# A change to a kernel

A Trainium2 kernel in raw Bass for eight cores. Each change is traced through the code before it is run; then its result is given, and at the end why.

## The inputs

From the reference program:

~~~python
kernel_name = 'mk_conv_seq_d1_conv_nchw256_fca91c'
_drawn_inputs = setup_inputs
def setup_inputs(seed: int = 0):
    np.random.seed(seed)
    _w = jnp.asarray
    def _rec_inputs():
        import jax
        import jax.numpy as jnp
        _gk = jax.random.key(seed)
        x = -0.0002091 + 1 * jax.random.normal(jax.random.fold_in(_gk, 1), (32, 256, 56, 56), jnp.float32)
        return x
    x = _rec_inputs()
    def _L0_conv_setup():
        import jax, jax.numpy as jnp
        import numpy as np
        N, C, H, W = (32, 256, 56, 56)
        COUT = 256
        E = 4
        D = 64
        EPS = 1e-05
        def _batchnorm(x, scale, bias):
            m = jnp.mean(x, axis=(0, 2, 3), keepdims=True)
            v = jnp.var(x, axis=(0, 2, 3), keepdims=True)
            xn = (x - m) * jax.lax.rsqrt(v + EPS)
            return xn * scale[None, :, None, None] + bias[None, :, None, None]
        key = jax.random.key(seed)
        ks = jax.random.split(key, 8)
        x = jax.random.normal(ks[0], (N, C, H, W), dtype=jnp.float32)
        dw_w = jax.random.normal(ks[1], (C, 1, 3, 3), dtype=jnp.float32) * 0.1
        bn1_scale = jnp.ones((C,), jnp.float32)
        bn1_bias = jnp.zeros((C,), jnp.float32)
        proj_w = jax.random.normal(ks[2], (D, C), dtype=jnp.float32) * 0.05
        proj_b = jnp.zeros((D,), jnp.float32)
        prototypes = jax.random.normal(ks[3], (E, D), dtype=jnp.float32) * 0.02
        gamma = jnp.array(1.0, jnp.float32)
        expert_w = jax.random.normal(ks[4], (E, COUT, C), dtype=jnp.float32) * 0.05
        bn2_scale = jnp.ones((COUT,), jnp.float32)
        bn2_bias = jnp.zeros((COUT,), jnp.float32)
        return {'x': x, 'dw_w': dw_w, 'bn1_scale': bn1_scale, 'bn1_bias': bn1_bias, 'proj_w': proj_w, 'proj_b': proj_b, 'prototypes': prototypes, 'gamma': gamma, 'expert_w': expert_w, 'bn2_scale': bn2_scale, 'bn2_bias': bn2_bias}
    _L0_conv_all = _L0_conv_setup()
    _L0_conv_in = {k: v for k, v in _L0_conv_all.items() if k in ('dw_w', 'bn1_scale', 'bn1_bias', 'proj_w', 'proj_b', 'prototypes', 'gamma', 'expert_w', 'bn2_scale', 'bn2_bias', )}
    del _L0_conv_all
    return {
        "x": x,
        "L0_conv_dw_w": _L0_conv_in["dw_w"],
        "L0_conv_bn1_scale": _L0_conv_in["bn1_scale"],
        "L0_conv_bn1_bias": _L0_conv_in["bn1_bias"],
        "L0_conv_proj_w": _L0_conv_in["proj_w"],
        "L0_conv_proj_b": _L0_conv_in["proj_b"],
        "L0_conv_prototypes": _L0_conv_in["prototypes"],
        "L0_conv_gamma": _L0_conv_in["gamma"],
        "L0_conv_expert_w": _L0_conv_in["expert_w"],
        "L0_conv_bn2_scale": _L0_conv_in["bn2_scale"],
        "L0_conv_bn2_bias": _L0_conv_in["bn2_bias"],
    }
def setup_inputs(seed=0):
    import zlib
    import numpy as np
    out = dict(_drawn_inputs(seed))
    spreads = {'L0_conv_bn1_scale': (1.0, 0.2),
     'L0_conv_bn1_bias': (0.0, 0.1),
     'L0_conv_proj_b': (0.0, 0.676),
     'L0_conv_bn2_scale': (1.0, 0.2),
     'L0_conv_bn2_bias': (0.0, 0.1)}
    factors = {}
    for name, (base, spread) in spreads.items():
        noise = np.random.default_rng([zlib.crc32(name.encode()), seed]).standard_normal(out[name].shape)
        drawn = base * np.exp(spread * noise) if base else spread * noise
        out[name] = jnp.asarray(drawn.astype(out[name].dtype))
    for name, factor in factors.items():
        out[name] = (out[name] * factor).astype(out[name].dtype)
    return out
~~~

## The kernel

This version passes the check below. Parts that the changes do not touch are left out, as marked.

~~~python
from contextlib import ExitStack
import numpy as np
import concourse.bass as bass
from concourse import mybir
fp32 = mybir.dt.float32
bf16 = mybir.dt.bfloat16
ALU = mybir.AluOpType
ACT = mybir.ActivationFunctionType
AX = mybir.AxisListType
N, C, H, W = 32, 256, 56, 56
E, D, COUT = 4, 64, 256
EPS = 1e-5
CORES = 8
OWN = COUT // CORES
P = 128
G = C // P
PIX = N * H * W
TAPS = 9
SIDE = 8
POS = SIDE * SIDE
HALO = 2
GRID = H // SIDE
GRID_ROW = GRID * N
COLS = GRID * GRID_ROW
DOWN = COLS - GRID_ROW
SUB = COLS // 4
PAIRS = C // 2
X_SLOTS, STAGE_SLOTS = 4, 4
BANK = 512
TOP = [(r, c) for c in reversed(range(SIDE)) for r in range(HALO)]
LEFT = [(r, c) for c in range(HALO) for r in range(HALO, SIDE)]
INNER = [(r, c) for r in range(HALO, SIDE) for c in range(HALO, SIDE)]
QUAD = P // 4
BASE = TOP + LEFT + INNER
SOURCE = BASE[:QUAD]
BELOW_AT, BASE_AT, BESIDE_AT = 0, QUAD, 3 * QUAD
CORNER_FROM, CORNER_AT, CORNER_STEP = len(TOP) - 4, QUAD // 2, 4
UNUSED = (-1, -1)
WINDOW = [(r + SIDE, c) for r, c in TOP] + [UNUSED] * (QUAD - CORNER_AT) + BASE + [(r, c + SIDE) for r, c in SOURCE]
for _i, (_r, _c) in enumerate(TOP[CORNER_FROM:]):
    WINDOW[CORNER_AT + _i * CORNER_STEP] = (_r + SIDE, _c + SIDE)
LAST_ROW = slice(BELOW_AT, BELOW_AT + len(TOP), 2)
LAST_COL = slice(SOURCE.index((0, 0)), SOURCE.index((SIDE - 1, 0)) + 1)
BESIDE_LAST_COL = slice(BESIDE_AT + LAST_COL.start, BESIDE_AT + LAST_COL.stop)
CORNER_LAST_ROW = slice(WINDOW.index((SIDE, SIDE + 1)), QUAD, 2 * CORNER_STEP)
CORNER_LAST_COL = slice(WINDOW.index((SIDE, SIDE)), QUAD, CORNER_STEP)
LAST_COL_ROWS = [r for r, c in SOURCE[LAST_COL]] + [r for r, c in WINDOW[CORNER_LAST_COL]]
_USED = [w for w in WINDOW if w != UNUSED and max(w) < SIDE + HALO]
# ... lines 49 to 52 left out
TERMS = 3
ROW_GROUPS = 4
GROUP_ROWS = TERMS * TAPS
PLACE = POS // ROW_GROUPS * P
BLOCK_PAIRS = 8
BLOCK_CH = 2 * BLOCK_PAIRS
BLOCKS = PAIRS // BLOCK_PAIRS
AT_ONCE = 16
PARTS = POS // AT_ONCE
OF_GROUP = AT_ONCE // ROW_GROUPS
PART_COLS = OF_GROUP * BLOCK_CH
AHEAD = 2
PART_PAIRS = [i for i in range(BLOCK_PAIRS) if i % 3][:PARTS]
PREPARE_AT = 4
KEPT = 192
KEPT_FIRST = 88
SENT = COLS - KEPT
ALL_TILES = PIX // P
SENT_TILES = POS * SENT // P
TILES = 8
TILES_OF = [2, 6] + [TILES] * (SENT_TILES // TILES - 1)
SENT_UNITS = len(TILES_OF)
TILES_OF += [TILES] * ((ALL_TILES - SENT_TILES) // TILES)
TILE_FROM = [sum(TILES_OF[:u]) for u in range(len(TILES_OF) + 1)]
UNITS = len(TILES_OF)
CV_SLOTS = 3
EXPERT_COLS = E * OWN
COLUMNS = EXPERT_COLS + D + E
TILE_AT = BANK // 2
FLUSHES = 16
FLUSH_PAIRS = PAIRS // FLUSHES
BLOCK_ENDS = [33, 65, 86, 95, UNITS]
MEASURED_PER_UNIT = 4
PIECES = 16
PIECE_TILES = ALL_TILES // PIECES
PIECE = PIECE_TILES * OWN
R_SLOTS, RING_SLOTS, LATE_SLOTS = 5, 4, 5
EARLY = R_SLOTS + LATE_SLOTS
OWN_AT = [2 * FLUSHES + 6 * i + 4 for i in range(EARLY)]
X_PLACES = R_SLOTS + RING_SLOTS + LATE_SLOTS
PE_PIECES = [1, 3, 5, 7, 9, 11, 14]
POOL_SCALES = PE_PIECES[5:]
OTHER_PIECES = [i for i in range(PIECES) if i not in PE_PIECES]
OUT_ORDER = [0, 1, 2, 3, 4, 5, 6, 7, 8, 10, 9, 12, 11, 13, 14, 15]
BANK_TILES = [13, 12, 12, 12]
TERM_AT = 32
TAPS_SIZE = 2 * BLOCK_CH * POS
X_SIZE = X_SLOTS * 2 * COLS
KEPT_SIZE = KEPT_FIRST * KEPT
PROD_SIZE = TILES * (EXPERT_COLS + D)
MIXED = ALL_TILES * OWN
LATE_AT = PROD_SIZE + MIXED
KEPT_AT = TAPS_SIZE + X_SIZE + PLACE // 2
ARENA = max(KEPT_AT + KEPT_SIZE, LATE_AT + LATE_SLOTS * PIECE)
RING = STAGE_SLOTS * COLS
RESID_KEPT = (PAIRS - KEPT_FIRST) * KEPT
# ... lines 109 to 111 left out
def build(nc, x, x_last_row, x_last_col, taps, term_masks, taps_place, bn1s, bn1b, proj, projT, projb, protoT, gamma,
          experts, bn2s, bn2b, x_own, out):
    conv = nc.dram_tensor("conv_scratch", (PAIRS, G * POS, SENT), fp32, kind="Internal").ap()
    conv_kept_dram = nc.dram_tensor("conv_of_last_columns", (PAIRS, G * POS, KEPT), fp32, kind="Internal").ap()
# ... lines 116 to 119 left out
    with ctx:
        def sb(name, shape, dt=fp32):
            return ctx.enter_context(nc.sbuf_tensor(name, shape, dt))
        def sem(name):
            return ctx.enter_context(nc.semaphore(name))
# ... lines 125 to 131 left out
        mixed = arena[:, PROD_SIZE:LATE_AT]
        mixture = mixed.rearrange("p (t o) -> p t o", o=OWN)
        SQ_AT = TILES * EXPERT_COLS
# ... lines 135 to 142 left out
        def kept_columns(first, count=1):
            where, at = (kept_first, first) if first < KEPT_FIRST else (kept_second, first - KEPT_FIRST)
            return where[:, at:at + count]
        def x_res(i):
            slot = i % X_PLACES
            where, at = (resid, slot) if slot < R_SLOTS else (ring, slot - EARLY)
            if R_SLOTS <= slot < EARLY:
                where, at = arena[:, LATE_AT:ARENA], slot - R_SLOTS
            return where[:, at * PIECE:(at + 1) * PIECE].rearrange("p (t o) -> p t o", o=OWN)
# ... lines 152 to 166 left out
        shift_terms = sb("shift_in_terms", [TERMS * TERM_AT, BANK_TILES[0], OWN], bf16)
        shift_high = sb("shift_high", [TERMS * TERM_AT, 2, OWN], bf16)
        shift_rest = sb("shift_rest", [TERMS * TERM_AT, 2, OWN])
        ident = sb("identity", [P, P])
# ... lines 171 to 173 left out
        mv1 = sb("mean_var_by_position", [P, PAIRS, 2])
# ... lines 175 to 178 left out
        half_col = sb("mean_of_half", [P, G])
        all_mean = sb("mean_of_all_everywhere", [P, P])
# ... lines 181 to 183 left out
        var1, root1, inv1, tmp1 = (sb(f"{n}1", [P, G]) for n in ("var_eps", "root", "inverse", "newton"))
# ... lines 185 to 193 left out
        mv2 = sb("mean_var2", [P, OWN, 2])
        off2, off2_sq, spread2 = sb("off_mean2", [P, OWN]), sb("off_mean2_sq", [P, OWN]), sb("spread2", [P, OWN])
        mean2, aff2 = sb("mean2", [P, OWN]), sb("affine2", [P, 2, OWN])
        var2, root2, inv2, tmp2 = (sb(f"{n}2", [P, OWN]) for n in ("var_eps", "root", "inverse", "newton"))
        psum = [ctx.enter_context(nc.psum_tensor(f"psum{i}", [P, 4 * BANK], fp32)) for i in range(2)]
        scaled_piece = psum[1][:, 0:PIECE].rearrange("p (t o) -> p t o", o=OWN)
        scale_again = psum[1][:, 4 * BANK - OWN:]
        def unit_psum(u):
            return psum[u % 2][:, 0:TILES_OF[u] * TILE_AT].rearrange("p (t c) -> p t c", c=TILE_AT)
        def part_with(p):
            block, i = p // BLOCK_PAIRS + 1, p % BLOCK_PAIRS
            return (block, PART_PAIRS.index(i)) if block < BLOCKS and i in PART_PAIRS else None
        def parts_by(p):
            return sum(part_with(q) is not None for q in range(p + 1))
        def part_places(block, part):
            return taps_at[:, block % 2, :, AT_ONCE * part:AT_ONCE * (part + 1)].rearrange("p c (g i) -> p c g i", g=ROW_GROUPS)
        def part_psum(half, at):
            return (psum[half].rearrange("p (g q) -> p g q", q=BANK)[:, :, at:at + PART_COLS]
                    .rearrange("p g (i c) -> p c g i", i=OF_GROUP))
# ... lines 213 to 224 left out
        aggregated, averages, centred = sem("aggregated"), sem("averages"), sem("centred")
        var_ready, root_ready, norm_ready = sem("var_ready"), sem("root_ready"), sem("norm_ready")
        step_done = sem("vector_step_done")
# ... lines 228 to 230 left out
        kept_copied, kept_out = sem("kept_copied"), sem("kept_stored")
        x_res_in = [sem(f"x_own_loaded{i}") for i in range(X_PLACES)]
        shifted, scaled, scaled_pool, summed = sem("x_shifted"), sem("mixture_scaled"), sem("mixture_scaled_by_pool"), sem("summed")
        out_ready, out_ready_pe = sem("out_ready"), sem("out_ready_of_pe_pieces")
        evacuated_half = sem("first_half_of_pe_piece_evacuated")
        ident_cleared, ident_ready, pe_summed, shift_ready = sem("identity_cleared"), sem("identity_ready"), sem("summed_by_pe"), sem("shift_terms_ready")
        out_stored = sem("out_stored")
        N_PARAMS = 10
        HALO_LOADS, CORNER_LOADS = 16 * 4, 16 * 2
        def wait_cleared(engine, p):
            if p < X_SLOTS // 2:
                engine.wait_ge(cleared, p + 1)
            elif p < X_SLOTS:
                engine.wait_ge(cleared_pool, p + 1 - X_SLOTS // 2)
        def load_corner(queue, p):
            s = p % X_SLOTS
            for h in range(2):
                queue.dma_start(x_rows[CORNER_AT:QUAD:CORNER_STEP, s, h * GRID:(h + 1) * GRID - 1, 0:GRID_ROW - N],
                             x[p, CORNER_FROM:len(TOP), h].rearrange("o (y q) -> o y q", q=GRID_ROW)[:, 1:, N:]
                             ).then_inc(corner_in[s], 16)
        def load_corner_ends(queue, p):
            s, across = p % X_SLOTS, len(TOP) // 2
            queue.dma_start(x_ring[CORNER_LAST_ROW, s, :, DOWN:COLS - N], x_last_row[p, across - 2:across, :, N:]).then_inc(halo_in[s], 16)
            queue.dma_start(x_rows[CORNER_LAST_COL, s, :, GRID_ROW - N:], x_last_col[p, SIDE:]).then_inc(halo_in[s], 16)
        def load_last(queue, p):
            s = p % X_SLOTS
            queue.dma_start(x_ring[LAST_ROW, s, :, DOWN:], x_last_row[p]).then_inc(halo_in[s], 16)
            queue.dma_start(x_rows[BESIDE_LAST_COL, s, :, GRID_ROW - N:], x_last_col[p, 0:SIDE]).then_inc(halo_in[s], 16)
        block = ctx.enter_context(nc.Block())
        @block.sync
        def _(sp):
            def load_patch(p):
                sp.dma_start(x_ring[BASE_AT:BESIDE_AT, p % X_SLOTS], x[p]).then_inc(patch_in[p % X_SLOTS], 16)
# ... lines 264 to 296 left out
            def load_conv(u):
                pixels, first = (conv_pixels, 0) if u < SENT_UNITS else (kept_pixels, SENT_TILES)
                sp.dma_start(y[:, u % CV_SLOTS, :, 0:TILES_OF[u] * P],
                             pixels[:, :, (TILE_FROM[u] - first) * P:(TILE_FROM[u + 1] - first) * P]
                             ).then_inc(cv_in[u % CV_SLOTS], 16)
            def load_own(i):
                sp.dma_start(x_res(i), x_own[:, i * PIECE:(i + 1) * PIECE].rearrange("p (t o) -> p t o", o=OWN)
                             ).then_inc(x_res_in[i % X_PLACES], 16)
            for u in range(CV_SLOTS):
                load_conv(u)
            for u in range(UNITS - CV_SLOTS):
# ... lines 308 to 315 left out
                if u in OWN_AT:
                    load_own(OWN_AT.index(u))
            sp.wait_ge(unit_done, UNITS)
            for i in range(EARLY, X_PLACES):
                load_own(i)
            for i in OUT_ORDER:
                if i in PE_PIECES:
                    sp.wait_ge(out_ready_pe, PE_PIECES.index(i) + 1)
                else:
                    sp.wait_ge(out_ready, OTHER_PIECES.index(i) + 1)
                sp.dma_start(out[:, i * PIECE:(i + 1) * PIECE], mixed[:, i * PIECE:(i + 1) * PIECE]
                             ).then_inc(out_stored, 16)
                if i + X_PLACES < PIECES:
                    load_own(i + X_PLACES)
            sp.wait_ge(out_stored, 16 * PIECES)
        @block.tensor
        def _(pe):
            pe.wait_ge(place_in, 16)
            pe.wait_ge(terms_ready, 1)
            def place_part(block, part, half, at):
                for i in range(AT_ONCE):
                    i, group = divmod(i, ROW_GROUPS)
                    rows, to = slice(32 * group, 32 * group + GROUP_ROWS), group * BANK + at + i * BLOCK_CH
                    done = nc.tensor.matmul(psum[half][:, to:to + BLOCK_CH], place[rows, OF_GROUP * part + i, :],
                                            tap_terms[rows, block * BLOCK_CH:(block + 1) * BLOCK_CH], start=True, stop=True)
                return done
            for part in range(PARTS):
                half, i = divmod(part, PARTS // 2)
                done = place_part(0, part, half, i * PART_COLS)
                if i == PARTS // 2 - 1:
                    done.then_inc(placed, 1)
            pe.wait_ge(placed_act, PARTS // 2)
            pe.wait_ge(placed_dve, PARTS // 2)
            for p in range(PAIRS):
                s, block = p % X_SLOTS, p // BLOCK_PAIRS
                if p >= 2:
                    pe.wait_ge(conv_kept, p - 1)
                    if part_with(p - 2):
                        pe.wait_ge(placed_act, PARTS // 2 + parts_by(p - 2))
                if p % BLOCK_PAIRS == 0:
                    pe.wait_ge(placed_act, PARTS // 2 + parts_by(p - 1))
                pe.wait_ge(below_copied, p + 1)
                pe.wait_ge(below_copied_pool, p + 1)
                pe.wait_ge(beside_copied, p + 1)
                pe.wait_ge(halo_in[s], HALO_LOADS * (p // X_SLOTS + 1))
                pe.wait_ge(corner_in[s], CORNER_LOADS * (p // X_SLOTS + 1))
                for j in range(COLS // SUB):
                    for h in range(2):
# ... lines 364 to 366 left out
                if part_with(p):
                    done = place_part(*part_with(p), p % 2, SUB)
                done.then_inc(conv_done, 1)
            pe.wait_ge(conv_kept, PAIRS)
            pe.wait_ge(fold_ready, 1)
            fold = psum[1][:, 3 * BANK:4 * BANK]
            for g in range(G):
                nc.tensor.matmul(fold[:, g * E:(g + 1) * E], proj_rows[:, g * P:(g + 1) * P], linear[:, :],
                                 start=True, stop=True)
            nc.tensor.matmul(fold[:, G * E:(G + 1) * E], ones[:, :], from_bias_sq[:, :],
                             start=True, stop=True).then_inc(folded, 1)
            pe.wait_ge(aggregated, PAIRS)
            nc.tensor.matmul(psum[0][:, 0:PAIRS], half_mean[:, :], mv1[:, :, 0], start=True, stop=True).then_inc(averages, 1)
            nc.tensor.matmul(psum[1][:, 0:G], mv1[:, :, 0], half_col[:, :], start=True, stop=True)
            pe.wait_ge(centred, 1)
            nc.tensor.matmul(psum[1][:, BANK:BANK + G], spread[:, :], half_col[:, :], start=True, stop=True).then_inc(averages, 1)
            pe.wait_ge(fold_copied, 1)
            for u in range(UNITS):
                pe.wait_ge(y_ready, G * (u + 1))
                if u >= 2:
                    pe.wait_ge(gated, u - 1)
                for t in range(TILES_OF[u]):
                    for g in range(G):
                        done = nc.tensor.matmul(unit_psum(u)[:, t, 0:COLUMNS], y[:, u % CV_SLOTS, g, t * P:(t + 1) * P],
                                                weights[:, g, :], start=g == 0, stop=g == G - 1)
                done.then_inc(unit_done, 1)
            pe.wait_ge(aggregated, PAIRS + 1)
            nc.tensor.matmul(psum[0][:, 0:OWN], all_mean[:, :], mv2[:, :, 0], start=True, stop=True).then_inc(averages, 1)
            pe.wait_ge(centred, 2)
            nc.tensor.matmul(psum[1][:, 0:OWN], all_mean[:, :], spread2[:, :], start=True, stop=True).then_inc(averages, 1)
            pe.wait_ge(ident_ready, 1)
            for k, i in enumerate(PE_PIECES):
                pe.wait_ge(x_res_in[i % X_PLACES], 16 * (i // X_PLACES + 1))
                if i in POOL_SCALES:
                    pe.wait_ge(scaled_pool, POOL_SCALES.index(i) + 1)
                else:
                    pe.wait_ge(scaled, k + 1)
                pe.wait_ge(shift_ready, 1)
                first = 0
                for bank, n in enumerate(BANK_TILES):
                    if k >= 1 and bank == 0:
                        pe.wait_ge(evacuated_half, k)
                    if k >= 1 and bank == 2:
                        pe.wait_ge(out_ready_pe, k)
                    there = psum[0][:, bank * BANK:bank * BANK + n * OWN]
                    at = i * PIECE_TILES + first
                    nc.tensor.matmul(there, ident[:, :], mixed[:, at * OWN:(at + n) * OWN], start=True, stop=False)
                    nc.tensor.matmul(there, ident[:, :], x_res(i)[:, first:first + n].rearrange("p t o -> p (t o)"),
                                     start=False, stop=False)
                    done = nc.tensor.matmul(there, term_ones[:, :], shift_terms[:, 0:n, :].rearrange("p t o -> p (t o)"),
                                            start=False, stop=True)
                    first += n
                    if bank % 2:
                        done.then_inc(pe_summed, 1)
        @block.gpsimd
        def _(pool):
            for i in range(X_SLOTS // 2, X_SLOTS):
                nc.gpsimd.memset(x_ring[0:QUAD, i], 0.0)
                nc.gpsimd.memset(x_rows[BESIDE_AT:P, i, :, GRID_ROW - N:], 0.0).then_inc(cleared_pool, 1)
                pool.wait_ge(cleared_pool, i + 1 - X_SLOTS // 2)
            nc.gpsimd.memset(ident[:, :], 0.0).then_inc(ident_cleared, 1)
            pool.wait_ge(ident_cleared, 1)
            nc.gpsimd.affine_select(out=ident[:, :], in_=ident[:, :], compare_op=ALU.not_equal, fill=1.0, base=0,
                                    pattern=[[-1, P]], channel_multiplier=1).then_inc(ident_ready, 1)
            def copy_below(p):
                if p >= AHEAD + 1:
                    pool.wait_ge(kept_copied, p - AHEAD)
                wait_cleared(pool, p)
                pool.wait_ge(patch_in[p % X_SLOTS], 16 * (p // X_SLOTS + 1))
                nc.gpsimd.tensor_copy(x_ring[BELOW_AT:BELOW_AT + len(TOP), p % X_SLOTS, 1, 0:DOWN],
                                      x_ring[BASE_AT:BASE_AT + len(TOP), p % X_SLOTS, 1, GRID_ROW:]).then_inc(below_copied_pool, 1)
            for p in range(X_SLOTS):
                wait_cleared(pool, p)
                load_corner(pool, p)
            pool.wait_ge(ident_ready, 1)
            for p in range(AHEAD):
                copy_below(p)
                pool.wait_ge(below_copied_pool, p + 1)
            for p in range(PAIRS):
                if p + AHEAD < PAIRS:
                    copy_below(p + AHEAD)
                    pool.wait_ge(below_copied_pool, p + AHEAD + 1)
                pool.wait_ge(conv_kept, p + 1)
                nc.gpsimd.tensor_copy(kept_columns(p)[:, 0], stage[:, p % STAGE_SLOTS, SENT:COLS]).then_inc(kept_copied, 1)
                if p + X_SLOTS < PAIRS:
                    load_corner(pool, p + X_SLOTS)
            pool.wait_ge(norm_ready, 2)
            def shift(i):
                pool.wait_ge(x_res_in[i % X_PLACES], 16 * (i // X_PLACES + 1))
                own = x_res(i)
                nc.gpsimd.tensor_tensor(own, own, aff2[:, 1, :].unsqueeze(1).broadcast_to([P, PIECE_TILES, OWN]),
                                        ALU.add).then_inc(shifted, 1)
            for k, i in enumerate(OTHER_PIECES):
                shift(i)
                if k in (5, 7):
                    piece = mixture[:, POOL_SCALES[(k - 5) // 2] * PIECE_TILES:(POOL_SCALES[(k - 5) // 2] + 1) * PIECE_TILES, :]
                    nc.gpsimd.tensor_tensor(piece, piece, aff2[:, 0, :].unsqueeze(1).broadcast_to([P, PIECE_TILES, OWN]),
                                            ALU.mult).then_inc(scaled_pool, 1)
        @block.scalar
        def _(act):
            def copy_below(p):
                wait_cleared(act, p)
                act.wait_ge(patch_in[p % X_SLOTS], 16 * (p // X_SLOTS + 1))
                nc.scalar.activation(x_ring[BELOW_AT:BELOW_AT + len(TOP), p % X_SLOTS, 0, 0:DOWN],
                                     x_ring[BASE_AT:BASE_AT + len(TOP), p % X_SLOTS, 0, GRID_ROW:], ACT.Copy
                                     ).then_inc(below_copied, 1)
            for p in range(AHEAD):
                copy_below(p)
                if p == 0:
                    act.wait_ge(placed, 1)
                    for part in range(PARTS // 2):
                        nc.scalar.activation(part_places(0, part), part_psum(0, part * PART_COLS), ACT.Copy).then_inc(placed_act, 1)
            for p in range(PAIRS):
                act.wait_ge(conv_done, p + 1)
                if part_with(p):
                    nc.scalar.activation(part_places(*part_with(p)), part_psum(p % 2, SUB), ACT.Copy).then_inc(placed_act, 1)
                if p >= STAGE_SLOTS:
                    act.wait_ge(conv_out[p % STAGE_SLOTS], 16 * (p // STAGE_SLOTS))
# ... lines 485 to 496 left out
            def make_y(u):
                s = u % CV_SLOTS
                act.wait_ge(cv_in[s], 16 * (u // CV_SLOTS + 1))
                for g in range(G):
                    here = y[:, s, g, 0:TILES_OF[u] * P]
                    nc.scalar.activation(here, here, ACT.Relu, bias=aff1[:, 1, g:g + 1],
                                         scale=aff1[:, 0, g:g + 1]).then_inc(y_ready, 1)
            act.wait_ge(norm_ready, 1)
            make_y(0)
            for u in range(UNITS):
                if u + 1 < UNITS:
                    make_y(u + 1)
                act.wait_ge(unit_done, u + 1)
                if u >= 1:
                    act.wait_ge(summed_q, u)
                nc.scalar.activation(squares[:, 0:TILES_OF[u]], unit_psum(u)[:, :, EXPERT_COLS:EXPERT_COLS + D], ACT.Square).then_inc(squared, 1)
                act.wait_ge(beyond_ready, u + 1)
                n = TILES_OF[u]
                nc.scalar.activation(exps[:, 0:n], beyond[:, 0:n], ACT.Exp, scale=gam[:, 2:3]).then_inc(exp_ready, 1)
            nc.scalar.activation(root_of_one[:, :], ones[:, 0:1], ACT.Sqrt)
            act.wait_ge(var_ready, 2)
            nc.scalar.activation(root2[:, :], var2[:, :], ACT.Sqrt).then_inc(root_ready, 1)
            def relu(i):
                act.wait_ge(summed, OTHER_PIECES.index(i) + 1)
                piece = mixed[:, i * PIECE:(i + 1) * PIECE]
                nc.scalar.activation(piece, piece, ACT.Relu).then_inc(out_ready, 1)
            def relu_of_pe(i):
                k = PE_PIECES.index(i)
                split, rest = i * PIECE + BANK_TILES[0] * OWN, BANK_TILES[1] * OWN
                act.wait_ge(pe_summed, 2 * k + 1)
                nc.scalar.activation(mixed[:, i * PIECE:split], psum[0][:, 0:BANK_TILES[0] * OWN], ACT.Relu)
                nc.scalar.activation(mixed[:, split:split + rest], psum[0][:, BANK:BANK + rest], ACT.Relu).then_inc(evacuated_half, 1)
                act.wait_ge(pe_summed, 2 * k + 2)
                nc.scalar.activation(mixed[:, split + rest:(i + 1) * PIECE].rearrange("p (j q) -> p j q", q=rest),
                                     psum[0][:, 2 * BANK:].rearrange("p (j q) -> p j q", q=BANK)[:, :, 0:rest],
                                     ACT.Relu).then_inc(out_ready_pe, 1)
            for i in OUT_ORDER:
                if i in PE_PIECES:
# ... lines 535 to 538 left out
        def _(dve):
            steps = [0]
            def step(instruction):
                instruction.then_inc(step_done, 1)
                steps[0] += 1
                dve.wait_ge(step_done, steps[0])
            for i in range(X_SLOTS // 2):
                nc.vector.memset(x_ring[0:QUAD, i], 0.0)
# ... lines 547 to 557 left out
            def copy_beside(p):
                s = p % X_SLOTS
                dve.wait_ge(patch_in[s], 16 * (p // X_SLOTS + 1))
                nc.vector.tensor_copy(x_rows[BESIDE_AT:P, s, :, 0:GRID_ROW - N],
                                      x_rows[BASE_AT:BASE_AT + QUAD, s, :, N:]).then_inc(beside_copied, 1)
# ... lines 563 to 584 left out
            for p in range(PAIRS):
                if p + AHEAD < PAIRS:
                    copy_beside(p + AHEAD)
                dve.wait_ge(conv_kept, p + 1)
                for j in range(COLS // SUB):
                    done = nc.vector.bn_stats(st1[:, p % STAGE_SLOTS, 6 * j:6 * (j + 1)],
                                              stage[:, p % STAGE_SLOTS, j * SUB:(j + 1) * SUB])
                done.then_inc(conv_measured, 1)
                dve.wait_ge(conv_measured, p + 1)
                nc.vector.bn_aggr(mv1[:, p, :], st1[:, p % STAGE_SLOTS, :]).then_inc(aggregated, 1)
                if p == PREPARE_AT:
                    prepare()
            def about_mean(n, off, off_sq, spread_of, mv, mean_everywhere):
                step(nc.vector.tensor_tensor(off, mv[:, :, 0], mean_everywhere, ALU.subtract))
                step(nc.vector.tensor_tensor(off_sq, off, off, ALU.mult))
                nc.vector.tensor_tensor(spread_of, off_sq, mv[:, :, 1], ALU.add).then_inc(centred, 1)
            def normalise(n, var, mean, var_eps, root, inverse, newton, aff, params):
                nc.vector.tensor_scalar(var_eps, var, EPS, None, ALU.add).then_inc(var_ready, 1)
                dve.wait_ge(root_ready, n)
                step(nc.vector.reciprocal(inverse, root))
                step(nc.vector.tensor_tensor(newton, inverse, inverse, ALU.mult))
                step(nc.vector.tensor_tensor(newton, newton, var_eps, ALU.mult))
                step(nc.vector.tensor_scalar(newton, newton, -0.5, 1.5, ALU.mult, ALU.add))
                step(nc.vector.tensor_tensor(inverse, inverse, newton, ALU.mult))
                step(nc.vector.tensor_tensor(aff[:, 0, :], inverse, params[:, 0, :], ALU.mult))
                step(nc.vector.tensor_tensor(newton, mean, aff[:, 0, :], ALU.mult))
                nc.vector.tensor_tensor(aff[:, 1, :], params[:, 1, :], newton, ALU.subtract).then_inc(norm_ready, 1)
            dve.wait_ge(folded, 1)
            fold = psum[1][:, 3 * BANK:4 * BANK]
            nc.vector.tensor_copy(weights[:, :, EXPERT_COLS + D:], fold[:, 0:G * E].rearrange("p (g e) -> p g e", g=G))
            nc.vector.tensor_copy(constant[:, :], fold[:, G * E:(G + 1) * E]).then_inc(fold_copied, 1)
            dve.wait_ge(aggregated, PAIRS)
            dve.wait_ge(averages, 1)
            about_mean(1, off_mean[:, :], off_mean_sq[:, :], spread[:, :], mv1, psum[0][:, 0:PAIRS])
            dve.wait_ge(averages, 2)
            step(nc.vector.tensor_copy(mean1[:, :], psum[1][:, 0:G]))
            normalise(1, psum[1][:, BANK:BANK + G], mean1[:, :], var1[:, :], root1[:, :], inv1[:, :], tmp1[:, :], aff1, bn1)
            blocks = list(zip([0] + BLOCK_ENDS[:-1], BLOCK_ENDS))
            to_measure = []
            def measure(count):
                done = None
                for b, k in to_measure[:count]:
                    first, end = blocks[b]
                    done = nc.vector.bn_stats(st2[:, k, b].rearrange("p h s -> p (h s)"),
                                              mixture[:, TILE_FROM[first]:TILE_FROM[end], 2 * k:2 * k + 2])
                del to_measure[:count]
                return done
            for u in range(UNITS):
                here, n = unit_psum(u), TILES_OF[u]
                def by_tile(a):
                    return a[:, 0:n].unsqueeze(2).broadcast_to([P, n, E])
                dve.wait_ge(squared, u + 1)
                nc.vector.tensor_tensor(dist[:, 0:n], here[:, :, EXPERT_COLS + D:COLUMNS],
                                        constant[:, :].unsqueeze(1).broadcast_to([P, n, E]), ALU.add)
                nc.vector.tensor_reduce(out=q_norm[:, 0:n], in_=squares[:, 0:n], axis=AX.X, op=ALU.add).then_inc(summed_q, 1)
                dve.wait_ge(summed_q, u + 1)
                step(nc.vector.tensor_tensor(dist[:, 0:n], dist[:, 0:n], by_tile(q_norm), ALU.add))
                step(nc.vector.tensor_reduce(out=nearest[:, 0:n], in_=dist[:, 0:n], axis=AX.X, op=ALU.min))
                nc.vector.tensor_tensor(beyond[:, 0:n], dist[:, 0:n], by_tile(nearest), ALU.subtract).then_inc(beyond_ready, 1)
                dve.wait_ge(exp_ready, u + 1)
                step(nc.vector.tensor_reduce(out=total[:, 0:n], in_=exps[:, 0:n], axis=AX.X, op=ALU.add))
                step(nc.vector.reciprocal(inv_total[:, 0:n], total[:, 0:n]))
                step(nc.vector.tensor_tensor(gates[:, 0:n], exps[:, 0:n], by_tile(inv_total), ALU.mult))
                nc.vector.tensor_tensor(prod[:, 0:n], here[:, :, 0:EXPERT_COLS].rearrange("p t (e o) -> p t e o", e=E),
                                        gates[:, 0:n].unsqueeze(3).broadcast_to([P, n, E, OWN]), ALU.mult).then_inc(gated, 1)
                if u in BLOCK_ENDS:
                    to_measure += [(BLOCK_ENDS.index(u), k) for k in range(OWN // 2)]
                measure(MEASURED_PER_UNIT)
                dve.wait_ge(gated, u + 1)
                step(nc.vector.tensor_tensor(prod[:, 0:n, 0:E // 2], prod[:, 0:n, 0:E // 2], prod[:, 0:n, E // 2:], ALU.add))
                step(nc.vector.tensor_tensor(mixture[:, TILE_FROM[u]:TILE_FROM[u + 1], :], prod[:, 0:n, 0], prod[:, 0:n, 1], ALU.add))
            to_measure += [(len(blocks) - 1, k) for k in range(OWN // 2)]
            step(measure(len(to_measure)))
            for o in range(OWN):
                done = nc.vector.bn_aggr(mv2[:, o, :], st2[:, o // 2, :, o % 2, :])
            done.then_inc(aggregated, 1)
            dve.wait_ge(aggregated, PAIRS + 1)
            dve.wait_ge(averages, 3)
            step(nc.vector.tensor_copy(mean2[:, :], psum[0][:, 0:OWN]))
            about_mean(2, off2[:, :], off2_sq[:, :], spread2[:, :], mv2, mean2[:, :])
            dve.wait_ge(averages, 4)
            normalise(2, psum[1][:, 0:OWN], mean2[:, :], var2[:, :], root2[:, :], inv2[:, :], tmp2[:, :], aff2, bn2)
            dve.wait_ge(norm_ready, 2)
            step(nc.vector.tensor_copy(scale_again, aff2[:, 0, :]))
            every_tile = scale_again.unsqueeze(1).broadcast_to([P, PIECE_TILES, OWN])
            def tiles_of(i):
                return mixture[:, i * PIECE_TILES:(i + 1) * PIECE_TILES, :]
            def scale(i):
                nc.vector.tensor_tensor(tiles_of(i), tiles_of(i), every_tile, ALU.mult).then_inc(scaled, 1)
            rows = slice(0, TERMS * TERM_AT)
            step(nc.vector.tensor_copy(shift_high[:, 0], aff2[rows, 1, :]))
            step(nc.vector.tensor_tensor(shift_rest[:, 0], aff2[rows, 1, :], shift_high[:, 0], ALU.subtract))
            step(nc.vector.tensor_copy(shift_high[:, 1], shift_rest[:, 0]))
            step(nc.vector.tensor_tensor(shift_rest[:, 1], shift_rest[:, 0], shift_high[:, 1], ALU.subtract))
            for term, part in enumerate((shift_high[:, 0], shift_high[:, 1], shift_rest[:, 1])):
                own = slice(term * TERM_AT, (term + 1) * TERM_AT)
                done = nc.vector.tensor_copy(shift_terms[own], part[own].unsqueeze(1).broadcast_to([TERM_AT, BANK_TILES[0], OWN]))
            done.then_inc(shift_ready, 1)
            for k, i in enumerate(OTHER_PIECES):
                if k < len(PE_PIECES) - len(POOL_SCALES):
                    scale(PE_PIECES[k])
                step(nc.vector.tensor_tensor(scaled_piece, tiles_of(i), every_tile, ALU.mult))
                dve.wait_ge(shifted, k + 1)
                nc.vector.tensor_tensor(tiles_of(i), scaled_piece, x_res(i), ALU.add).then_inc(summed, 1)
                dve.wait_ge(summed, k + 1)
def places():
    at = np.zeros((P, POS // ROW_GROUPS, P), np.float32)
    for o in range(POS):
        part, group, i = o // AT_ONCE, o % AT_ONCE // OF_GROUP, o % OF_GROUP
        for t in range(TAPS):
            k = WINDOW.index((o // SIDE + t // 3, o % SIDE + t % 3))
            for term in range(TERMS):
                at[32 * group + term * TAPS + t, OF_GROUP * part + i, k] = 1.0
    return at.astype(mybir.dt.np(bf16))
def term_masks():
    at = np.zeros((ROW_GROUPS, 32, TERMS), np.float32)
    for term in range(TERMS):
        at[:, term * TAPS:(term + 1) * TAPS, term] = 1.0
    return at.reshape(P, TERMS)
def kernel(**inputs):
# ... lines 705 to 718 left out
    for term in range(TERMS):
# ... lines 720 to 729 left out
    def own(core):
        mine = slice(core * OWN, (core + 1) * OWN)
        laid = {
            "experts": arr["expert_w"][:, mine].transpose(2, 0, 1).reshape(C, EXPERT_COLS),
            "bn2s": arr["bn2_scale"][mine], "bn2b": arr["bn2_bias"][mine],
            "x_own": by_patch[mine].transpose(2, 1, 0).reshape(P, MIXED),
        }
        return {k: np.ascontiguousarray(v) for k, v in laid.items()}
    laid = [{**shared, **own(core)} for core in range(CORES)]
    nc = bacc.Bacc("TRN2", target_bir_lowering=False, num_devices=CORES)
    args = {k: nc.dram_tensor(f"in_{k}", v.shape, mybir.dt.from_np(v.dtype), kind="ExternalInput").ap()
            for k, v in laid[0].items()}
    out = nc.dram_tensor("out", (P, MIXED), fp32, kind="ExternalOutput").ap()
# ... lines 743 to 753 left out
~~~

## The check

Each version is built for the chip and then run in the instruction-level simulator with its race detector on. The run must end, and the outputs must be finite and agree with the reference within bounds. A version can fail by a data race, a semaphore race, a deadlock, NaN or inf, wrong values, a read of memory that it has not written, or a refusal by the build. The simulator fills memory that was never written with NaN and refuses most reads of bytes that still belong to an earlier tile. The race detector takes semaphore waits and drains, with what follows from them, as order. Queue order serves between TensorE's matmuls and transposes, except in the row-tile case below; on another engine it does not order a compute instruction's write after an earlier compute instruction's read, whatever the distance. It also counts as data races, when nothing orders them, two engines on one PSUM bank and 32-partition quadrant, reads included; two matmuls from different row tiles of one tiling mode into one bank and quadrant; and two Pool instructions in which different Q7 cores both read or both write the same 16 partitions, the cores being counted from each operand's start partition. A wait on an engine's compute instruction covers its earlier compute instructions. Most reads of SBUF or PSUM bytes last written under another tensor's name are refused, padding included.

## Change 1, to the kernel above

~~~diff
--- before.py
+++ after.py
@@ -81,8 +81,7 @@
 TILE_AT = BANK // 2
 FLUSHES = 16
 FLUSH_PAIRS = PAIRS // FLUSHES
-BLOCK_ENDS = [33, 65, 86, 95, UNITS]
-MEASURED_PER_UNIT = 4
+BLOCK_ENDS = [33, 65, 84, 93, UNITS]
 PIECES = 16
 PIECE_TILES = ALL_TILES // PIECES
 PIECE = PIECE_TILES * OWN
@@ -93,6 +92,8 @@
 PE_PIECES = [1, 3, 5, 7, 9, 11, 14]
 POOL_SCALES = PE_PIECES[5:]
 OTHER_PIECES = [i for i in range(PIECES) if i not in PE_PIECES]
+FIRST_HALF = PIECE_TILES // 2
+OTHER_PARTS = [(0, 0, FIRST_HALF), (0, FIRST_HALF, PIECE_TILES)] + [(i, 0, PIECE_TILES) for i in OTHER_PIECES[1:]]
 OUT_ORDER = [0, 1, 2, 3, 4, 5, 6, 7, 8, 10, 9, 12, 11, 13, 14, 15]
 BANK_TILES = [13, 12, 12, 12]
 TERM_AT = 32
@@ -231,6 +232,7 @@
         kept_copied, kept_out = sem("kept_copied"), sem("kept_stored")
         x_res_in = [sem(f"x_own_loaded{i}") for i in range(X_PLACES)]
         shifted, scaled, scaled_pool, summed = sem("x_shifted"), sem("mixture_scaled"), sem("mixture_scaled_by_pool"), sem("summed")
+        split_done = sem("shift_split")
         out_ready, out_ready_pe = sem("out_ready"), sem("out_ready_of_pe_pieces")
         evacuated_half = sem("first_half_of_pe_piece_evacuated")
         ident_cleared, ident_ready, pe_summed, shift_ready = sem("identity_cleared"), sem("identity_ready"), sem("summed_by_pe"), sem("shift_terms_ready")
@@ -321,13 +323,16 @@
             for i in OUT_ORDER:
                 if i in PE_PIECES:
                     sp.wait_ge(out_ready_pe, PE_PIECES.index(i) + 1)
-                else:
-                    sp.wait_ge(out_ready, OTHER_PIECES.index(i) + 1)
-                sp.dma_start(out[:, i * PIECE:(i + 1) * PIECE], mixed[:, i * PIECE:(i + 1) * PIECE]
-                             ).then_inc(out_stored, 16)
+                    sp.dma_start(out[:, i * PIECE:(i + 1) * PIECE], mixed[:, i * PIECE:(i + 1) * PIECE]
+                                 ).then_inc(out_stored, 16)
+                for n, (j, first, end) in enumerate(OTHER_PARTS):
+                    if i == j:
+                        part = slice(i * PIECE + first * OWN, i * PIECE + end * OWN)
+                        sp.wait_ge(out_ready, n + 1)
+                        sp.dma_start(out[:, part], mixed[:, part]).then_inc(out_stored, 16)
                 if i + X_PLACES < PIECES:
                     load_own(i + X_PLACES)
-            sp.wait_ge(out_stored, 16 * PIECES)
+            sp.wait_ge(out_stored, 16 * (len(PE_PIECES) + len(OTHER_PARTS)))
         @block.tensor
         def _(pe):
             pe.wait_ge(place_in, 16)
@@ -377,7 +382,7 @@
                              start=True, stop=True).then_inc(folded, 1)
             pe.wait_ge(aggregated, PAIRS)
             nc.tensor.matmul(psum[0][:, 0:PAIRS], half_mean[:, :], mv1[:, :, 0], start=True, stop=True).then_inc(averages, 1)
-            nc.tensor.matmul(psum[1][:, 0:G], mv1[:, :, 0], half_col[:, :], start=True, stop=True)
+            nc.tensor.matmul(psum[1][:, 0:G], mv1[:, :, 0], half_col[:, :], start=True, stop=True).then_inc(averages, 1)
             pe.wait_ge(centred, 1)
             nc.tensor.matmul(psum[1][:, BANK:BANK + G], spread[:, :], half_col[:, :], start=True, stop=True).then_inc(averages, 1)
             pe.wait_ge(fold_copied, 1)
@@ -391,12 +396,21 @@
                                                 weights[:, g, :], start=g == 0, stop=g == G - 1)
                 done.then_inc(unit_done, 1)
             pe.wait_ge(aggregated, PAIRS + 1)
-            nc.tensor.matmul(psum[0][:, 0:OWN], all_mean[:, :], mv2[:, :, 0], start=True, stop=True).then_inc(averages, 1)
+            nc.tensor.matmul(psum[1][:, BANK:BANK + OWN], all_mean[:, :], mv2[:, :, 0], start=True, stop=True).then_inc(averages, 1)
             pe.wait_ge(centred, 2)
             nc.tensor.matmul(psum[1][:, 0:OWN], all_mean[:, :], spread2[:, :], start=True, stop=True).then_inc(averages, 1)
             pe.wait_ge(ident_ready, 1)
             for k, i in enumerate(PE_PIECES):
                 pe.wait_ge(x_res_in[i % X_PLACES], 16 * (i // X_PLACES + 1))
+                first = 0
+                for bank, n in enumerate(BANK_TILES):
+                    if k >= 1 and bank == 0:
+                        pe.wait_ge(evacuated_half, k)
+                    if k >= 1 and bank == 2:
+                        pe.wait_ge(out_ready_pe, k)
+                    nc.tensor.matmul(psum[0][:, bank * BANK:bank * BANK + n * OWN], ident[:, :],
+                                     x_res(i)[:, first:first + n].rearrange("p t o -> p (t o)"), start=True, stop=False)
+                    first += n
                 if i in POOL_SCALES:
                     pe.wait_ge(scaled_pool, POOL_SCALES.index(i) + 1)
                 else:
@@ -404,15 +418,9 @@
                 pe.wait_ge(shift_ready, 1)
                 first = 0
                 for bank, n in enumerate(BANK_TILES):
-                    if k >= 1 and bank == 0:
-                        pe.wait_ge(evacuated_half, k)
-                    if k >= 1 and bank == 2:
-                        pe.wait_ge(out_ready_pe, k)
                     there = psum[0][:, bank * BANK:bank * BANK + n * OWN]
                     at = i * PIECE_TILES + first
-                    nc.tensor.matmul(there, ident[:, :], mixed[:, at * OWN:(at + n) * OWN], start=True, stop=False)
-                    nc.tensor.matmul(there, ident[:, :], x_res(i)[:, first:first + n].rearrange("p t o -> p (t o)"),
-                                     start=False, stop=False)
+                    nc.tensor.matmul(there, ident[:, :], mixed[:, at * OWN:(at + n) * OWN], start=False, stop=False)
                     done = nc.tensor.matmul(there, term_ones[:, :], shift_terms[:, 0:n, :].rearrange("p t o -> p (t o)"),
                                             start=False, stop=True)
                     first += n
@@ -450,14 +458,15 @@
                 nc.gpsimd.tensor_copy(kept_columns(p)[:, 0], stage[:, p % STAGE_SLOTS, SENT:COLS]).then_inc(kept_copied, 1)
                 if p + X_SLOTS < PAIRS:
                     load_corner(pool, p + X_SLOTS)
-            pool.wait_ge(norm_ready, 2)
-            def shift(i):
+            pool.wait_ge(split_done, 1)
+            def shift(i, first, end):
                 pool.wait_ge(x_res_in[i % X_PLACES], 16 * (i // X_PLACES + 1))
-                own = x_res(i)
-                nc.gpsimd.tensor_tensor(own, own, aff2[:, 1, :].unsqueeze(1).broadcast_to([P, PIECE_TILES, OWN]),
+                own = x_res(i)[:, first:end]
+                nc.gpsimd.tensor_tensor(own, own, aff2[:, 1, :].unsqueeze(1).broadcast_to([P, end - first, OWN]),
                                         ALU.add).then_inc(shifted, 1)
-            for k, i in enumerate(OTHER_PIECES):
-                shift(i)
+            for part in OTHER_PARTS:
+                shift(*part)
+                k = OTHER_PIECES.index(part[0])
                 if k in (5, 7):
                     piece = mixture[:, POOL_SCALES[(k - 5) // 2] * PIECE_TILES:(POOL_SCALES[(k - 5) // 2] + 1) * PIECE_TILES, :]
                     nc.gpsimd.tensor_tensor(piece, piece, aff2[:, 0, :].unsqueeze(1).broadcast_to([P, PIECE_TILES, OWN]),
@@ -516,10 +525,18 @@
             nc.scalar.activation(root_of_one[:, :], ones[:, 0:1], ACT.Sqrt)
             act.wait_ge(var_ready, 2)
             nc.scalar.activation(root2[:, :], var2[:, :], ACT.Sqrt).then_inc(root_ready, 1)
+            act.wait_ge(split_done, 1)
+            for term, part in enumerate((shift_high[:, 0], shift_high[:, 1], shift_rest[:, 1])):
+                own = slice(term * TERM_AT, (term + 1) * TERM_AT)
+                done = nc.scalar.activation(shift_terms[own], part[own].unsqueeze(1).broadcast_to([TERM_AT, BANK_TILES[0], OWN]),
+                                            ACT.Copy)
+            done.then_inc(shift_ready, 1)
             def relu(i):
-                act.wait_ge(summed, OTHER_PIECES.index(i) + 1)
-                piece = mixed[:, i * PIECE:(i + 1) * PIECE]
-                nc.scalar.activation(piece, piece, ACT.Relu).then_inc(out_ready, 1)
+                for n, (j, first, end) in enumerate(OTHER_PARTS):
+                    if i == j:
+                        act.wait_ge(summed, n + 1)
+                        part = mixed[:, i * PIECE + first * OWN:i * PIECE + end * OWN]
+                        nc.scalar.activation(part, part, ACT.Relu).then_inc(out_ready, 1)
             def relu_of_pe(i):
                 k = PE_PIECES.index(i)
                 split, rest = i * PIECE + BANK_TILES[0] * OWN, BANK_TILES[1] * OWN
@@ -603,9 +620,8 @@
                 dve.wait_ge(root_ready, n)
                 step(nc.vector.reciprocal(inverse, root))
                 step(nc.vector.tensor_tensor(newton, inverse, inverse, ALU.mult))
-                step(nc.vector.tensor_tensor(newton, newton, var_eps, ALU.mult))
-                step(nc.vector.tensor_scalar(newton, newton, -0.5, 1.5, ALU.mult, ALU.add))
-                step(nc.vector.tensor_tensor(inverse, inverse, newton, ALU.mult))
+                step(nc.vector.scalar_tensor_tensor(newton, newton, -0.5, var_eps, ALU.mult, ALU.mult))
+                step(nc.vector.scalar_tensor_tensor(inverse, newton, 1.5, inverse, ALU.add, ALU.mult))
                 step(nc.vector.tensor_tensor(aff[:, 0, :], inverse, params[:, 0, :], ALU.mult))
                 step(nc.vector.tensor_tensor(newton, mean, aff[:, 0, :], ALU.mult))
                 nc.vector.tensor_tensor(aff[:, 1, :], params[:, 1, :], newton, ALU.subtract).then_inc(norm_ready, 1)
@@ -618,6 +634,7 @@
             about_mean(1, off_mean[:, :], off_mean_sq[:, :], spread[:, :], mv1, psum[0][:, 0:PAIRS])
             dve.wait_ge(averages, 2)
             step(nc.vector.tensor_copy(mean1[:, :], psum[1][:, 0:G]))
+            dve.wait_ge(averages, 3)
             normalise(1, psum[1][:, BANK:BANK + G], mean1[:, :], var1[:, :], root1[:, :], inv1[:, :], tmp1[:, :], aff1, bn1)
             blocks = list(zip([0] + BLOCK_ENDS[:-1], BLOCK_ENDS))
             to_measure = []
@@ -641,51 +658,48 @@
                 step(nc.vector.tensor_tensor(dist[:, 0:n], dist[:, 0:n], by_tile(q_norm), ALU.add))
                 step(nc.vector.tensor_reduce(out=nearest[:, 0:n], in_=dist[:, 0:n], axis=AX.X, op=ALU.min))
                 nc.vector.tensor_tensor(beyond[:, 0:n], dist[:, 0:n], by_tile(nearest), ALU.subtract).then_inc(beyond_ready, 1)
+                if u in BLOCK_ENDS:
+                    to_measure += [(BLOCK_ENDS.index(u), k) for k in range(OWN // 2)]
+                measure(1)
                 dve.wait_ge(exp_ready, u + 1)
                 step(nc.vector.tensor_reduce(out=total[:, 0:n], in_=exps[:, 0:n], axis=AX.X, op=ALU.add))
                 step(nc.vector.reciprocal(inv_total[:, 0:n], total[:, 0:n]))
                 step(nc.vector.tensor_tensor(gates[:, 0:n], exps[:, 0:n], by_tile(inv_total), ALU.mult))
                 nc.vector.tensor_tensor(prod[:, 0:n], here[:, :, 0:EXPERT_COLS].rearrange("p t (e o) -> p t e o", e=E),
                                         gates[:, 0:n].unsqueeze(3).broadcast_to([P, n, E, OWN]), ALU.mult).then_inc(gated, 1)
-                if u in BLOCK_ENDS:
-                    to_measure += [(BLOCK_ENDS.index(u), k) for k in range(OWN // 2)]
-                measure(MEASURED_PER_UNIT)
+                measure((u >= BLOCK_ENDS[2]) + (u >= BLOCK_ENDS[3]))
                 dve.wait_ge(gated, u + 1)
                 step(nc.vector.tensor_tensor(prod[:, 0:n, 0:E // 2], prod[:, 0:n, 0:E // 2], prod[:, 0:n, E // 2:], ALU.add))
                 step(nc.vector.tensor_tensor(mixture[:, TILE_FROM[u]:TILE_FROM[u + 1], :], prod[:, 0:n, 0], prod[:, 0:n, 1], ALU.add))
+            assert not to_measure
             to_measure += [(len(blocks) - 1, k) for k in range(OWN // 2)]
             step(measure(len(to_measure)))
             for o in range(OWN):
                 done = nc.vector.bn_aggr(mv2[:, o, :], st2[:, o // 2, :, o % 2, :])
             done.then_inc(aggregated, 1)
             dve.wait_ge(aggregated, PAIRS + 1)
-            dve.wait_ge(averages, 3)
-            step(nc.vector.tensor_copy(mean2[:, :], psum[0][:, 0:OWN]))
-            about_mean(2, off2[:, :], off2_sq[:, :], spread2[:, :], mv2, mean2[:, :])
             dve.wait_ge(averages, 4)
+            about_mean(2, off2[:, :], off2_sq[:, :], spread2[:, :], mv2, psum[1][:, BANK:BANK + OWN])
+            step(nc.vector.tensor_copy(mean2[:, :], psum[1][:, BANK:BANK + OWN]))
+            dve.wait_ge(averages, 5)
             normalise(2, psum[1][:, 0:OWN], mean2[:, :], var2[:, :], root2[:, :], inv2[:, :], tmp2[:, :], aff2, bn2)
             dve.wait_ge(norm_ready, 2)
             step(nc.vector.tensor_copy(scale_again, aff2[:, 0, :]))
-            every_tile = scale_again.unsqueeze(1).broadcast_to([P, PIECE_TILES, OWN])
-            def tiles_of(i):
-                return mixture[:, i * PIECE_TILES:(i + 1) * PIECE_TILES, :]
-            def scale(i):
-                nc.vector.tensor_tensor(tiles_of(i), tiles_of(i), every_tile, ALU.mult).then_inc(scaled, 1)
             rows = slice(0, TERMS * TERM_AT)
             step(nc.vector.tensor_copy(shift_high[:, 0], aff2[rows, 1, :]))
             step(nc.vector.tensor_tensor(shift_rest[:, 0], aff2[rows, 1, :], shift_high[:, 0], ALU.subtract))
             step(nc.vector.tensor_copy(shift_high[:, 1], shift_rest[:, 0]))
-            step(nc.vector.tensor_tensor(shift_rest[:, 1], shift_rest[:, 0], shift_high[:, 1], ALU.subtract))
-            for term, part in enumerate((shift_high[:, 0], shift_high[:, 1], shift_rest[:, 1])):
-                own = slice(term * TERM_AT, (term + 1) * TERM_AT)
-                done = nc.vector.tensor_copy(shift_terms[own], part[own].unsqueeze(1).broadcast_to([TERM_AT, BANK_TILES[0], OWN]))
-            done.then_inc(shift_ready, 1)
-            for k, i in enumerate(OTHER_PIECES):
-                if k < len(PE_PIECES) - len(POOL_SCALES):
-                    scale(PE_PIECES[k])
-                step(nc.vector.tensor_tensor(scaled_piece, tiles_of(i), every_tile, ALU.mult))
+            nc.vector.tensor_tensor(shift_rest[:, 1], shift_rest[:, 0], shift_high[:, 1], ALU.subtract).then_inc(split_done, 1)
+            def every_tile(count):
+                return scale_again.unsqueeze(1).broadcast_to([P, count, OWN])
+            for k, (i, first, end) in enumerate(OTHER_PARTS):
+                if k < len(PE_PIECES) - len(POOL_SCALES) + 1 and k != 1:
+                    own = mixture[:, PE_PIECES[max(k - 1, 0)] * PIECE_TILES:(PE_PIECES[max(k - 1, 0)] + 1) * PIECE_TILES, :]
+                    nc.vector.tensor_tensor(own, own, every_tile(PIECE_TILES), ALU.mult).then_inc(scaled, 1)
+                own = mixture[:, i * PIECE_TILES + first:i * PIECE_TILES + end, :]
+                step(nc.vector.tensor_tensor(scaled_piece[:, first:end], own, every_tile(end - first), ALU.mult))
                 dve.wait_ge(shifted, k + 1)
-                nc.vector.tensor_tensor(tiles_of(i), scaled_piece, x_res(i), ALU.add).then_inc(summed, 1)
+                nc.vector.tensor_tensor(own, scaled_piece[:, first:end], x_res(i)[:, first:end], ALU.add).then_inc(summed, 1)
                 dve.wait_ge(summed, k + 1)
 def places():
     at = np.zeros((P, POS // ROW_GROUPS, P), np.float32)
~~~

### Trace

1. Hunks in diff order.
 - `BLOCK_ENDS` becomes [33, 65, 84, 93, UNITS]; `MEASURED_PER_UNIT` goes.
 - `FIRST_HALF` = 24 and `OTHER_PARTS` split piece 0 into two parts.
 - New semaphore `split_done`.
 - SP stores per part; the final `out_stored` count changes.
 - PE: an extra `averages` increment; the second-norm mean moves to `psum[1]` bank 1; x matmuls come first with start=True in `psum[0]`.
 - Pool shifts by part and waits on `split_done`.
 - ACT writes `shift_terms`; `relu` goes by part.
 - DVE: `normalise` uses `scalar_tensor_tensor`; new `averages` waits; `measure` moves; the mean comes from PSUM; the tail loop goes by part.

2. Constants. COLS = 7·224 = 1568, SENT = 1376, SENT_TILES = 688, ALL_TILES = 784. `TILES_OF` holds [2, 6], 85 eights, then 12 eights, so UNITS = 99. The last unit, 98, uses `psum[0]`; unit 97 uses `psum[1]`. PIECE_TILES = 49 and PIECE = 1568 columns.

3. Can `assert not to_measure` fire? Each block adds 16 entries.
 - From u=33 and from u=65 one goes per unit, with 32 and 19 units available.
 - From 84, two per unit for 9 units allow 18.
 - From 93, three per unit for units 93..98 allow 18.
 The list is empty each time. Block sizes are 256, 256, 152, 72 and 48 tiles; the largest `bn_stats` input stays 512 values. There are still five blocks, so `st2` keeps its indices.

4. Does the earlier `measure(1)` read unwritten `mixture`? At u=33 it reads tiles 0..255, last written by unit 32 under `step(...)`, whose wait has passed. Later writes to `mixture` by the tail loop follow `step(measure(...))`, a wait that covers earlier DVE reads. Closed.

5. `averages`, first norm. PE increments: 1 for `psum[0][:, 0:PAIRS]`, 2 for `psum[1][:, 0:G]`, 3 for bank 1 after `centred` 1. DVE waits 1, subtracts, waits 2, copies bank 0 into `mean1`, then waits 3 before reading bank 1. PE may write bank 1 during the DVE copy of bank 0; the Trainium skill's PSUM page says different banks run clean. All increments come from one engine whose matmuls complete in order, so no threshold is met by another increment.

6. Second norm. Increments 4 (`psum[1]` bank 1) and 5 (bank 0) meet `dve.wait_ge(averages, 4)` and 5. Are old readers of `psum[1]` finished? PE waits `aggregated` PAIRS+1, behind unit 98's `gated`, with every `squared` seen by DVE. `about_mean` takes one SBUF and one PSUM input, which is legal. `mean2` is copied from bank 1 while PE may write bank 0: separate banks. `normalise` reads `mean2` after a step wait.

7. `scalar_tensor_tensor` algebra: newton = (inv²·−0.5)·var_eps; inverse = (newton + 1.5)·inverse. That equals the old Newton step. Operands are SBUF tiles from partition 0, aliasing is elementwise exact, and each is a step.

8. PE x-first matmuls. For k=0, piece 1: `ident_ready` and `x_res_in[1]` are waited. Who last used `psum[0]`? Unit 98, whose ACT and DVE reads precede `aggregated`. The mean no longer sits there, so no reader remains. Four groups are open at once, but in four banks (416, 384, 384, 384 columns); a start clears only its own bank, so the later start=False matmuls accumulate. The mixed and term matmuls then finish each bank.

9. For k=1, does PE overwrite unread sums? Bank 0 waits `evacuated_half` 1, which follows ACT's reads of banks 0 and 1; bank 2 waits `out_ready_pe` 1, which follows the read of banks 2 and 3. Those depend on `pe_summed` 1 and 2 from the previous piece, already issued, and, as ACT takes piece 0 first, on `summed` 1 and 2, for which DVE and Pool wait for none of PE's pieces, so no cycle forms. ACT may read banks 2 and 3 while PE writes 0 and 1: different banks. For the last, piece 14, slot 0 needs count 32; SP issues that load after both parts of piece 0 are stored. It needs `out_ready` 2, which does not depend on piece 14.

10. Slot reuse: load 14 overwrites `x_res(0)`. SP has waited `out_ready` 1 and 2, hence `summed` 2, so DVE's reads and Pool's shifts of both halves are finished. Load 15 overwrites slot 1 after `out_ready_pe` 1, after PE's x matmuls.

11. `split_done`: DVE increments on the last split instruction, after waiting `norm_ready` 2 and the earlier steps. It covers `aff2` for Pool and `shift_high`, `shift_rest` for ACT. DVE writes none of these afterwards. ACT reaches the wait after `root_ready` 2, the last thing DVE needs from it before the split. No cycle.

12. ACT's three copies write `shift_terms` rows 0:32, 32:64, 64:96, all 13·32 values, SBUF to SBUF at matching partitions, with dtype conversion as before. The increment on the third covers the others; PE waits `shift_ready`.

13. Tail loop. k=0 scales PE piece index 0, k=1 skips, k=2..5 scale indices 1..4: five `scaled` increments for pieces 1, 3, 5, 7, 9. PE asks for 1..5, then `scaled_pool` 1 and 2. Pool's k is the index in `OTHER_PIECES`, so 5 and 7 come once each, at pieces 10 and 13. Good.

14. Part order: Pool `shifted`, DVE `summed`, ACT `out_ready` and SP all follow `OTHER_PARTS`; the OTHER pieces in `OUT_ORDER` ascend, so n = 0, 1 for piece 0, 2 for piece 2, up to 9 for 15. Tiles 0:24 and 24:49 are disjoint, so ACT's relu of one half does not touch DVE's work on the other. `scaled_piece` is rewritten only after `wait_ge(summed, k+1)`. Its one PSUM input per instruction is legal; `scale_again` at 2016..2047 is beyond 1568.

15. Final count: 7 + 10 stores give 16·17 = 272, equal to the new wait. ACT's calling loop is partly left out (535–538), but it sits outside the changed lines.

16. Weighing: nothing found leads to a failure. The riskiest new access is the early start=True x matmul into `psum[0]`; it is closed by the mean's move to `psum[1]`, by `aggregated` PAIRS+1, and by `evacuated_half` and `out_ready_pe` on later pieces. The forecast is a pass.

Verdict before the run: it passes the check (chance of passing: 90 in 100).

### Result

The version passed the check. It also gave the right result on a Trainium2 chip.

## Why change 1 passed

A near version failed with a data race:

~~~text
PsumBankConflict: PSUM bank conflict (core 0): PE WRITE(psum0) and the earlier DVE READ(psum0) both use PSUM bank 0, partitions 0-31, and nothing orders them: the earlier instruction is DVE instruction #2017 and engine PE is only synchronized with DVE instructions through #2016.
Prior Instruction I-12552 : DVE TensorCopy out=[dt.float32@mean2_set:[[32, 128], [1, 32]]] in=[dt.float32@psum0_set:[[2048, 128], [1, 32]]]  update:S[vector_step_done]++1
[cut]
~~~

From that version to this one:

~~~diff
--- before.py
+++ after.py
@@ -397,5 +397,5 @@
                 done.then_inc(unit_done, 1)
             pe.wait_ge(aggregated, PAIRS + 1)
-            nc.tensor.matmul(psum[0][:, 0:OWN], all_mean[:, :], mv2[:, :, 0], start=True, stop=True).then_inc(averages, 1)
+            nc.tensor.matmul(psum[1][:, BANK:BANK + OWN], all_mean[:, :], mv2[:, :, 0], start=True, stop=True).then_inc(averages, 1)
             pe.wait_ge(centred, 2)
             nc.tensor.matmul(psum[1][:, 0:OWN], all_mean[:, :], spread2[:, :], start=True, stop=True).then_inc(averages, 1)
@@ -680,6 +680,6 @@
             dve.wait_ge(aggregated, PAIRS + 1)
             dve.wait_ge(averages, 4)
-            about_mean(2, off2[:, :], off2_sq[:, :], spread2[:, :], mv2, psum[0][:, 0:OWN])
-            step(nc.vector.tensor_copy(mean2[:, :], psum[0][:, 0:OWN]))
+            about_mean(2, off2[:, :], off2_sq[:, :], spread2[:, :], mv2, psum[1][:, BANK:BANK + OWN])
+            step(nc.vector.tensor_copy(mean2[:, :], psum[1][:, BANK:BANK + OWN]))
             dve.wait_ge(averages, 5)
             normalise(2, psum[1][:, 0:OWN], mean2[:, :], var2[:, :], root2[:, :], inv2[:, :], tmp2[:, :], aff2, bn2)
~~~

The easiest place to break is the second norm's mean. PE now writes x into `psum[0]` with `start=True` before it waits for `scaled` or `shift_ready`. Between its wait for `aggregated` PAIRS + 1 and piece 1's x matmuls it waits only for `centred` 2, `ident_ready` and `x_res_in`.

In `about_mean` the `centred` increment sits on its last instruction. The copy to `mean2` comes after that, so `centred` 2 does not cover it.

The near version kept the mean in `psum[0][:, 0:OWN]`. Its message names exactly this pair: PE's write to bank 0 of psum0 and the DVE TensorCopy into `mean2_set`, DVE instruction #2017, with PE synchronized only through #2016. The rule is the message's and the PSUM page's: two engines on one bank and quadrant need an order.

Here the line is `nc.tensor.matmul(psum[1][:, BANK:BANK + OWN], all_mean[:, :], mv2[:, :, 0]`, with the copy reading the same place. PE's next write in `psum[1]` goes to `psum[1][:, 0:OWN]`, another bank, and its matmuls for the pieces write only `psum[0]`. The last DVE readers of `psum[0]` are then in unit 98, before `aggregated` reaches PAIRS + 1. Later pieces are held by `evacuated_half` and `out_ready_pe`.

The trace in hindsight. The forecast was right. Steps 6 and 8 decided it: step 6 puts the `mean2` copy in a bank PE does not write next, and step 8 says "The mean no longer sits there, so no reader remains". The trace did not spell out that `centred` 2 precedes the copy, which is the near version's fault. Step 2's tile counts, step 3's list counts and step 15's 272 recount correctly.

In step 9 "are stored" can mean only that SP has issued both stores, since it does not wait for `out_stored` there. The result settles the doubt about the unprinted ACT loop in step 15, and the moved x matmuls.

To carry over. When matmuls are moved ahead of a wait, list the last reader of each PSUM bank they write and check that a remaining wait covers that reader; an increment such as `centred` covers no read issued after it.
